# A change to a kernel

A Trainium2 kernel in raw Bass. Each change is traced through the code before it is run; then its result is given, and at the end why.

## The inputs

The reference program's inputs, by name, type and shape:

~~~text
L0_attn_x: float32 [1, 4096, 256]
L0_attn_Wq: float32 [256, 256]
L0_attn_bq: float32 [256]
L0_attn_Wk: float32 [2, 256, 256]
L0_attn_bk: float32 [2, 256]
L0_attn_Wv: float32 [2, 256, 256]
L0_attn_bv: float32 [2, 256]
L0_attn_Wo: float32 [256, 256]
L0_attn_bo: float32 [256]
L0_attn_ln_g: float32 [256]
L0_attn_ln_b: float32 [256]
L0_ffn_gate_w: float32 [256, 8]
L0_ffn_bias: float32 [8]
L0_ffn_up_w: float32 [8, 256, 1024]
L0_ffn_up_b: float32 [8, 1024]
L0_ffn_down_w: float32 [8, 1024, 256]
L0_ffn_down_b: float32 [8, 256]
L0_ffn_sw_up: float32 [256, 1024]
L0_ffn_sb_up: float32 [1024]
L0_ffn_sw_down: float32 [1024, 256]
L0_ffn_sb_down: float32 [256]
L0_c: float32 [1, 256]
L0_wmod: float32 [256, 1536]
~~~

## The kernel

This version passes the check below. Parts that the changes do not touch are left out, as marked.

~~~python
from contextlib import ExitStack
import concourse.bass as bass
from concourse import mybir
ALU = mybir.AluOpType
ACT = mybir.ActivationFunctionType
F32 = mybir.dt.float32
F32R = mybir.dt.float32r
BF16 = mybir.dt.bfloat16
U32 = mybir.dt.uint32
I32 = mybir.dt.int32
AX = mybir.AxisListType
P = 128
N, C = 4096, 256
NT = N // P
TG = 4
NG = NT // TG
CK = C // P
HEADS, D = 16, 16
KV = 2
E, TOPK = 8, 2
INNER = 4 * C
MK = INNER // P
TR = 2 * P
# ... lines 24 to 29 stand in the diff
EPS_LN, EPS = 1e-5, 1e-6
HALF = 512
# ... lines 32 to 34 left out
        self.nc, self.at = nc, start
# ... lines 36 to 43 left out
def adaln_block(nc, x, Wq, bq, Wk, bk, Wv, bv, Wo, bo, ln_g, ln_b, gate_w, gate_b, up_w, up_b,
                down_w, down_b, sw_up, sb_up, sw_down, sb_down, c, wmod, hs, shd, out):
# ... lines 46 to 56 stand in the diff
        if not isinstance(value, int):
            eng.sem_inc(waited, 1)
    def rsqrt(link, y, x, t, between=lambda n: None):
        link(nc.vector.tensor_scalar(t.bitcast(I32), x.bitcast(I32), 1, None, ALU.logical_shift_right))
        link(nc.vector.tensor_scalar(y.bitcast(I32), t.bitcast(I32), -1.0, float(0x5F3759DF), ALU.mult, ALU.add))
        for n in range(3):
            between(n)
            link(nc.vector.tensor_tensor(t, y, y, ALU.mult))
# ... lines 65 to 73 stand in the diff
    gate_a = keep("gate_a", [P, C], F32)
    scale_b = keep("scale_b", [P, C], F32)
    shift_b = keep("shift_b", [P, C], F32)
# ... lines 77 to 83 stand in the diff
    reg_e = keep("reg_e", [P, E], F32)
    etab = keep("etab", [P, ETL], I32)
# ... lines 86 to 111 left out
    bq_col = p1w("bq_col", [P, CK], F32)
    blocks = p1w("blocks", [P, P], F32)
    b1 = Map(nc, p1w.at)
# ... lines 115 to 119 left out
    ks_at = b1.at
    ks = b1("ks", [P, TG, KV * C], F32)
# ... lines 122 to 128 stand in the diff
    lnb_rows = b1("lnb_rows", [P, CK, P], F32)
    lng_col = b1("lng_col", [P, CK], F32)
# ... lines 131 to 135 left out
    mw_a = hole[0]("mw_a", [P, CK, 2 * C], F32)
# ... lines 137 to 143 left out
    wA = early("wA", [P, 2 * KV + 1, CK, C], F32)
# ... lines 145 to 152 left out
    sa_col = b1("sa_col", [P, CK], F32)
    sa_rows = b1("sa_rows", [P, CK, P], F32)
    assert b1.at <= SRAW, (b1.at, SRAW)
    N_ROW = 9
# ... lines 157 to 163 stand in the diff
        "consts", "c_silu", "c_spread", "mod_mm", "mod_ok", "wt_mm", "wa_ok", "w_hi1", "w_lo1", "kb_mm", "kb_ok",
        "qb_mm", "qb_ok", "pool0", "x_stat", "x_mv", "rs_ok", "v_mm", "v_raw", "v_eye", "v_done", "vb_mm", "vb_cp",
# ... lines 166 to 169 left out
    (xn_one, xn_ok, tp1, hi1, lo1, k_mm, k_ev, k_silu, k_sq, k_red, k_inv, k_n, g_mm, q_mm, q_silu,
     sw_hi, sw_lo) = [sem(n) for n in names]
    later = lambda g, n: not isinstance(g, int) or g >= n
# ... lines 173 to 177 left out
    with ExitStack() as mem, nc.Block() as block:
        psG = mem.enter_context(nc.psum_tensor("psG", [P, 4, HALF], F32))
# ... lines 180 to 182 left out
        def _(sp):
# ... lines 184 to 198 stand in the diff
                (gb_row[:], gate_b.partition_broadcast(P)),
# ... lines 200 to 202 left out
                (gw_raw[:], gate_w.rearrange("(k p) e -> p k e", p=P)),
# ... lines 204 to 211 stand in the diff
            sp.dma_start(sraw[:, 1].rearrange("p k n -> p (k n)").rearrange("p (k n) -> p k n", k=MK),
                         sw_down.rearrange("(k p) n -> p k n", p=P)).then_inc(ld_sh, 16)
        @block.gpsimd
        def _(pool):
            step = [0]
            def link(ins):
                step[0] += 1
                ins.then_inc(pool0, 1)
                pool.wait_ge(pool0, step[0])
            def rstd(g):
                at = slice(TG * g, TG * g + TG)
                pool.wait_ge(x_mv, TG * g + TG)
                nc.gpsimd.tensor_scalar(rs1[:, 2, at], mv1[:, at, 0], -1.0, None, ALU.mult)
                link(nc.gpsimd.tensor_scalar(rs1[:, 0, at], mv1[:, at, 1], EPS_LN, None, ALU.add))
                link(nc.gpsimd.tensor_tensor(rs1[:, 1, at], rs1[:, 0, at], expo[:, 1, 0:TG], ALU.pow))
                nc.gpsimd.tensor_tensor(rs1[:, 3, at], rs1[:, 2, at], rs1[:, 1, at], ALU.mult).then_inc(rs_ok, 1)
# ... lines 228 to 231 left out
            for k in range(CK):
                ins = nc.gpsimd.affine_select(out=eye2[:, k], in_=eye2[:, k], compare_op=ALU.not_equal, fill=1.0,
                                              base=P * k, pattern=[[-1, C]], channel_multiplier=1)
# ... lines 235 to 237 left out
            rstd(0)
# ... lines 239 to 245 stand in the diff
                                         base=0, pattern=[[-D, P // D]], channel_multiplier=1))
            link(nc.gpsimd.affine_select(out=heads[:], in_=heads[:], compare_op=ALU.is_ge, fill=0.0,
                                         base=D - 1, pattern=[[D, P // D]], channel_multiplier=-1))
            bl = blocks[:].rearrange("p (h d) -> p h d", d=D)
            link(nc.gpsimd.affine_select(out=bl, in_=one_f[:].rearrange("p (h d) -> p h d", d=D),
                                         compare_op=ALU.is_ge, fill=0.0,
# ... lines 252 to 263 stand in the diff
            nc.gpsimd.tensor_scalar(sbd_row[:], sbd_row[:], 0.1, None, ALU.mult)
            for i in range(KV):
                pool.wait_ge(v_raw, i + 1)
                nc.gpsimd.tensor_tensor(wA[:, 3 + i], wA[:, 3 + i], eye2[:], ALU.add).then_inc(v_eye, 1)
# ... lines 268 to 309 left out
        def _(act):
# ... lines 311 to 314 left out
            def normal(g, t):
                n = TG * g + t
                if t == 0:
                    act.wait_ge(rs_ok, g + 1)
                if g >= XR:
                    act.wait_ge(g_mm, TG * (g - XR) + t + 1)
                nc.scalar.activation(xn[:, g % XR, t, 0:C], X[:, n], ACT.Identity, bias=rs1[:, 3, n:n + 1],
                                     scale=rs1[:, 1, n:n + 1]).then_inc(xn_ok, 1)
# ... lines 323 to 334 left out
            for t in range(TG):
                normal(0, t)
            weight(1)
# ... lines 338 to 343 stand in the diff
                    act.wait_ge(k_n, TG * (g - 1) + t + 1)
                nc.scalar.activation(ks[:, t], kraw[:, t % 2], ACT.Silu).then_inc(k_silu, 1)
                act.wait_ge(k_silu, TG * g + t + 1)
                if g or t >= 2:
                    act.wait_ge(k_red, TG * g + t - 1)
                nc.scalar.activation(ksq[:, t % 2], ks[:, t], ACT.Square, bias=expo[:, 0, 0:1]).then_inc(k_sq, 1)
            def query(g, o):
                act.wait_ge(q_mm, CK * g + o + 1)
                nc.scalar.activation(qT[:, o, HALF * g:HALF * g + HALF], psR[:, o], ACT.Silu,
                                     bias=bq_col[:, o:o + 1]).then_inc(q_silu, 1)
            def rows():
                for i in range(2):
                    act.wait_ge(row_mm, i + 1)
                    nc.scalar.copy(rowm[:, 2 * i:2 * i + 2].rearrange("p a c -> p (a c)"), psG[:, 3 * i]
                                   ).then_inc(row_cp, 1)
            def values():
# ... lines 360 to 365 stand in the diff
                        nc.scalar.activation(wv[:, k, i * C:(i + 1) * C], wA[:, 3 + i, k], ACT.Copy,
                                             scale=s_col[:, k:k + 1]).then_inc(v_done, 1)
            def output():
                act.wait_ge(wo_mm, 1)
                nc.scalar.copy(woA[:].rearrange("p k n -> p (k n)"), psG[:, 0]).then_inc(wo_cp, 1)
                act.wait_ge(vb_mm, 1)
                nc.scalar.copy(bsum[:], psG[:, 1]).then_inc(vb_cp, 1)
                act.wait_ge(ub_mm, 1)
                nc.scalar.copy(ubias[:], psG[:, 2, 0:E * MK]).then_inc(ub_cp, 1)
                act.wait_ge(bo_mm, 1)
                nc.scalar.copy(bo_s[:], psG[:, 3, 0:C]).then_inc(bo_cp, 1)
            def project():
                act.wait_ge(wo_ga, 1)
                for k in range(CK):
                    nc.scalar.activation(woA[:, k], woA[:, k], ACT.Copy, scale=lng_col[:, k:k + 1]).then_inc(wo_ln, 1)
# ... lines 381 to 403 stand in the diff
            act.wait_ge(g_tp, 2)
            nc.scalar.copy(GT[:, 2:4].rearrange("p j k n -> p (j k n)"), psT[:, 1]).then_inc(g_tc, 1)
        @block.tensor
        def _(pe):
            pe.wait_ge(xn_one, 1)
            pe.wait_ge(c_silu, 1)
            pe.wait_ge(ld_ma, 16)
# ... lines 411 to 421 left out
            def turn(g, k):
                pe.wait_ge(xn_ok, TG * g + TG)
                if g:
                    pe.wait_ge(lo1, 2 * g - 1 + k)
                for t in range(TG):
                    mm = nc.tensor.transpose(psT[:, k, t * P:(t + 1) * P], xn[:, g % XR, t, k * P:(k + 1) * P], ident[:])
                mm.then_inc(tp1, 1)
# ... lines 429 to 435 left out
            pe.wait_ge(wa_ok, 2)
            for i in range(KV):
                for k in range(CK):
# ... lines 439 to 450 stand in the diff
                if g == 0 and t == 0:
# ... lines 452 to 493 left out
            def values():
                pe.wait_ge(ld_v, 48)
                weight(3, 1).then_inc(v_mm, 1)
                weight(4, 2).then_inc(v_mm, 1)
            def output():
# ... lines 499 to 512 left out
                for k in range(CK):
                    mm = nc.tensor.matmul(psG[:, 3, 0:C], lnb_rows[:, k], woA[:, k], start=(k == 0), stop=(k == CK - 1))
# ... lines 515 to 520 stand in the diff
                    values()
                if g == 1:
                    pe.wait_ge(vb_cp, 1)
                    pe.wait_ge(ub_cp, 1)
# ... lines 525 to 544 stand in the diff
            for j in range(4):
                pe.wait_ge(g_cp, 4)
                for k in range(CK):
                    at = (j % 2) * C + k * P
# ... lines 549 to 553 left out
            pe.wait_ge(q_silu, CK * NG - 1)
            for j in range(4):
                kv, hf = j // 2, j % 2
                for k in range(CK):
                    at = kv * C + hf * P
                    mm = nc.tensor.matmul(psR[:, 0, j * P:(j + 1) * P], GT[:, j, k], wv[:, k, at:at + P],
                                          start=(k == 0), stop=(k == CK - 1))
            mm.then_inc(s_mm, 1)
# ... lines 562 to 568 stand in the diff
                    dve.wait_ge(x_stat, n + 1)
                    nc.vector.bn_aggr(mv1[:, n], bn0[:, n]).then_inc(x_mv, 1)
            def weight(i):
# ... lines 572 to 575 left out
                nc.vector.tensor_tensor(wA[:, i], t2, eye2[:], ALU.add).then_inc(wa_ok, 1)
# ... lines 577 to 592 left out
            nc.vector.tensor_copy(sa_rows[:], psG[:, 0, 0:CK].unsqueeze(2).broadcast_to([P, CK, P])).then_inc(mod_ok, 1)
# ... lines 594 to 596 left out
            def low(g, k):
                dve.wait_ge(hi1, 2 * g + k + 1)
                nc.vector.tensor_tensor(hT[:, g % 2, 1, k], psT[:, k], f32(hT[:, g % 2, 0, k]), ALU.subtract
# ... lines 600 to 613 stand in the diff
                nc.vector.scalar_tensor_tensor(
# ... lines 615 to 618 left out
            flat = lambda t: t[:].rearrange("p t h -> p (t h)")
            def body(g, more):
# ... lines 621 to 625 left out
                def reduce(t):
                    dve.wait_ge(k_sq, TG * g + t + 1)
# ... lines 628 to 667 stand in the diff
                unit(NG - 1, t)
            dve.wait_ge(g_mm, TG * NG)
            for j in (0, 1):
                nc.vector.tensor_copy(Gs[:, j], psG[:, j, 0:C + 1]).then_inc(g_cp, 1)
# ... lines 672 to 688 left out
    b2 = Map(nc, after_q)
# ... lines 690 to 699 left out
    h2 = b2("h2", [P, 2, TG, ROW], F32)
# ... lines 701 to 714 left out
    pf = b2("pf", [P, TG, TOPK], F32)
# ... lines 716 to 732 left out
    tcmp = gej[:].rearrange("p j e -> p (j e)")[:, 0:E * NT // 2].rearrange("p (e t) -> p e t", e=E)
    tabf = b2("tabf", [P, 4, ETL], F32)
# ... lines 735 to 741 stand in the diff
    W = CK * INNER
    slot0, slot1 = Map(nc, q_at), Map(nc, phase)
# ... lines 744 to 751 stand in the diff
    down_v = down_w.rearrange("e (k p) n -> e p k n", p=P)
    def weights(sp, e):
        sp.dma_start(raw_up[:], up_v[bass.ds(e, 1)].rearrange("a p k n -> p (a k) n")).then_inc(up_in, 16)
        sp.dma_start(raw_dn[:], down_v[bass.ds(e, 1)].rearrange("a p k n -> p (a k) n")).then_inc(dn_in, 16)
    def split_hi(act, n, s):
        for i in range(2):
            wait(act, (up_in, dn_in)[i], 16 * n + 16)
# ... lines 759 to 763 left out
    def split_lo(dve, n, s):
        for i in range(2):
            src = (raw_up, raw_dn)[i][:].rearrange("p k n -> p (k n)")
            hi, lo = [(wup, wdn)[i][s][:, a].rearrange("p k n -> p (k n)") for a in range(2)]
            for h in range(2):
                at = slice(h * W // 2, (h + 1) * W // 2)
                dve.wait_ge(w_hi, 4 * n + 2 * i + h + 1)
                ins = nc.vector.tensor_tensor(lo[:, at], src[:, at], f32(hi[:, at]), ALU.subtract)
            ins.then_inc(w_ok, 1)
# ... lines 773 to 782 stand in the diff
        body(2, 0, True, True)
        with eng.Fori(1, NG // 2 - 1) as i:
# ... lines 785 to 789 left out
    with ExitStack() as mem, nc.Block() as block:
# ... lines 791 to 795 left out
        NORM, GATE, RANK, TOTAL = 0, 64, 96, 128
# ... lines 797 to 993 left out
        def _(dve):
            def body(g, q, att_on, ffn_on):
# ... lines 996 to 1004 left out
                    def link(ins):
                        n[0] += 1
                        ins.then_inc(rq_ok, 1)
                        dve.wait_ge(rq_ok, STEPS * g + n[0])
# ... lines 1009 to 1091 left out
                def choose():
# ... lines 1093 to 1105 left out
                    for k in range(TOPK):
                        last = nc.vector.tensor_tensor(wd[:, k], oh[:, k], wt[:, :, k:k + 1].broadcast_to([P, TG, E]),
# ... lines 1108 to 1114 stand in the diff
                                                 run[:].unsqueeze(1).broadcast_to([P, TG, E]), ALU.add))
                    step(nc.vector.tensor_tensor(rk[:], rk[:], reg_e[:].unsqueeze(1).broadcast_to([P, TG, E]), ALU.add))
                    step(nc.vector.tensor_tensor(run[:], psM[:, TOTAL:TOTAL + E], run[:], ALU.add))
                    for k in range(TOPK):
                        nc.vector.tensor_tensor(rk2[:], rk[:], oh[:, k], ALU.mult).then_inc(pf_ok, 1)
# ... lines 1120 to 1125 stand in the diff
                def shared_read():
                    dve.wait_ge(d_mm, MK * f + MK)
                    if later(f, 1):
                        dve.wait_ge(sh_st, 16 * f)
# ... lines 1130 to 1187 left out
            def link(ins):
                tn[0] += 1
                ins.then_inc(tb_d, 1)
                dve.wait_ge(tb_d, tn[0])
# ... lines 1192 to 1220 left out
            def table_rows():
# ... lines 1222 to 1225 left out
                link(nc.vector.scalar_tensor_tensor(tabf[:, 2], io_t[:], float(TR), tabf[:, 2], ALU.mult, ALU.add))
# ... lines 1227 to 1232 stand in the diff
                link(nc.vector.tensor_reduce(tabf[:, 0], gej[:], AX.X, ALU.add))
                nc.vector.tensor_copy(ntab[:], tabf[:, 0]).then_inc(tab_ok, 1)
            pf_ok = sem("pf_ok")
            staggered(dve, body)
        @block.gpsimd
        def _(pool):
            def body(g, q, att_on, ffn_on):
                f, r = g - 1, 1 - q
                def rstd(i):
                    wait(pool, stat2, 8 * g + TG * (i + 1))
                    nc.gpsimd.tensor_scalar(rs2[:, i, 0], mv2[:, i, :, 1], EPS_LN, None, ALU.add).then_inc(rse2, 1)
                    wait(pool, rse2, 2 * g + i + 1)
                    nc.gpsimd.tensor_tensor(rs2[:, i, 1], rs2[:, i, 0], expo[:, 1, 0:TG], ALU.pow).then_inc(rstd2, 1)
# ... lines 1246 to 1267 left out
            def link(ins):
                n[0] += 1
                ins.then_inc(tb_pool, 1)
                wait(pool, tb_pool, n[0])
            link(nc.gpsimd.iota(io_t[:], [[1, ETL]], base=0, channel_multiplier=0,
                                allow_small_or_imprecise_dtypes=True))
            link(nc.gpsimd.iota(io_k[:], [[0, E], [TR, NT // 2]], base=0, channel_multiplier=0,
                                allow_small_or_imprecise_dtypes=True))
            link(nc.gpsimd.memset(upto[:], 1.0))
# ... lines 1277 to 1288 stand in the diff
                sp.wait_ge(x_ev, 2 * f + 2)
                sp.dma_start(xr_v[:, bass.ds(TG * f, TG), :], X[:, bass.ds(TG * f, TG), :]).then_inc(x_st, 16)
            sp.wait_ge(tab_ok, 2)
            weights(sp, entry(sp, etab, 0, E - 1))
            sp.wait_ge(tb_c, 1)
            sp.wait_ge(tab_ok, 1)
# ... lines 1295 to 1308 stand in the diff
    meta = b3("meta", [P, 2, 2, META], F32)
    eT = b3("eT", [P, 2, 2, CK, TR], F32R)
    gu = b3("gu", [P, 2, 2, TR], F32)
    gTh = b3("gTh", [P, 2, MK, TR], F32R)
# ... lines 1313 to 1325 stand in the diff
    o_st = [sem(f"o_st{i}") for i in range(2)]
    m_in = [sem(f"m_in{i}") for i in range(2)]
# ... lines 1328 to 1343 left out
    FULL = N * TOPK // TR
    with ExitStack() as mem, nc.Block() as block:
# ... lines 1346 to 1349 left out
        def _(sp):
            def rows(j, u):
                row = entry(sp, rtab, j, E * REG - TR)
                if later(j, 2):
                    wait(sp, ht_mm, j - 1)
                sp.dma_start(hin[:, u], hs[bass.ds(row, TR), 0:C].rearrange("(h p) c -> p h c", p=P)
                             ).then_inc(h_in[u], 16)
            def ahead(j):
                e = entry(sp, ntab, j, E - 1)
                k = entry(sp, ktab, j, E)
# ... lines 1360 to 1382 stand in the diff
        @block.tensor
        def _(pe):
            def turn_h(j, u, i):
                pe.wait_ge(h_in[u], 16 * i + 16)
                if later(j, 1):
                    pe.wait_ge(ht_lo, j)
# ... lines 1389 to 1441 left out
        def _(act):
# ... lines 1443 to 1462 left out
            def chunks(j, u, e):
                for c in range(MC):
                    wait(act, eu_mm, MC * j + c + 1)
                    if later(j, 1) or c >= 2:
                        wait(act, eu_lo, MC * j + c - 1)
                    for m in range(2):
                        nc.scalar.activation(gu[:, c % 2, m], psU[:, c, m * TR:(m + 1) * TR], ACT.Gelu,
                                             bias=ubias[:, bass.ds(e * MK + 2 * c + m, 1)]).then_inc(eu_g, 1)
                    act.wait_ge(eu_g, MK * j + 2 * c + 2)
# ... lines 1472 to 1482 stand in the diff
            tiles(act, body)
        @block.vector
        def _(dve):
# ... lines 1486 to 1493 left out
            def low(j, u):
                dve.wait_ge(ht_hi, j + 1)
                nc.vector.tensor_tensor(eT[:, u, 1].rearrange("p k n -> p (k n)"), psH[:],
                                        f32(eT[:, u, 0].rearrange("p k n -> p (k n)")), ALU.subtract).then_inc(ht_lo, 1)
            def low_g(j, u):
                for c in range(MC):
# ... lines 1500 to 1528 stand in the diff
            def body(j, u, more, i):
# ... lines 1530 to 1538 left out
            low(0, 0)
# ... lines 1540 to 1573 stand in the diff
        "L0_attn_Wo", "L0_attn_bo", "L0_attn_ln_g", "L0_attn_ln_b", "L0_ffn_gate_w", "L0_ffn_bias",
# ... lines 1575 to 1592 left out
~~~

## The check

Each version is built for the chip and then run in the instruction-level simulator with its race detector on. The run must end, and the outputs must be finite and agree with the reference within bounds. A version can fail by a data race, a semaphore race, a deadlock, NaN or inf, wrong values, a read of memory that it has not written, or a refusal by the build. The simulator fills memory that was never written with NaN and refuses most reads of bytes that still belong to an earlier tile. The race detector takes semaphore waits and drains, with what follows from them, as order. Queue order serves between TensorE's matmuls and transposes, except in the row-tile case below; on another engine it does not order a compute instruction's write after an earlier compute instruction's read, whatever the distance. It also counts as data races, when nothing orders them, two engines on one PSUM bank and 32-partition quadrant, reads included; two matmuls from different row tiles of one tiling mode into one bank and quadrant; and two Pool instructions in which different Q7 cores both read or both write the same 16 partitions, the cores being counted from each operand's start partition. A wait on an engine's compute instruction covers its earlier compute instructions. Most reads of SBUF or PSUM bytes last written under another tensor's name are refused, padding included.

## Change 1, to the kernel above

~~~diff
--- before.py
+++ after.py
@@ -24,6 +24,7 @@
 REG = N + TR
 ET = N * TOPK // TR + E - 1
 ETL = ET + 1
+BIG = 65536
 META = 16
 ROW = C + META
 SLOT = 4 * CK * INNER
@@ -46,11 +47,12 @@
     f32 = lambda ap: ap.bitcast(F32)
     ctx = ExitStack()
     sem = lambda name: ctx.enter_context(nc.semaphore(name))
-    sx = nc.dram_tensor("sum_x", (N + 2 * P, 2 * C), F32, kind="Internal").ap()
-    sx_half = sx.rearrange("n (a c) -> (n a) c", c=C)
+    sx = nc.dram_tensor("shared_x_part", (N, 3 * C), F32, kind="Internal").ap()
+    sx_third = sx.rearrange("n (a c) -> (n a) c", c=C)
     x_v = x[0].rearrange("(p t) c -> p t c", t=NT)
-    shd_v = sx[0:N, 0:C].rearrange("(p t) c -> p t c", t=NT)
-    xr_v = sx[0:N, C:2 * C].rearrange("(p t) c -> p t c", t=NT)
+    shd_v = sx[:, 0:C].rearrange("(p t) c -> p t c", t=NT)
+    xr_v = sx[:, C:2 * C].rearrange("(p t) c -> p t c", t=NT)
+    zero_v = sx[:, 2 * C:3 * C].rearrange("(p t) c -> p t c", t=NT)
     waited = sem("waited")
     def wait(eng, semaphore, value):
         eng.wait_ge(semaphore, value)
@@ -65,9 +67,20 @@
             link(nc.vector.scalar_tensor_tensor(t, x, -0.5, t, ALU.mult, ALU.mult))
             link(nc.vector.scalar_tensor_tensor(y, t, 1.5, y, ALU.add, ALU.mult))
     RSQRT = 11
+    def inverse_norm(link, y, x, t):
+        link(nc.vector.tensor_scalar(t.bitcast(I32), x.bitcast(I32), 1, None, ALU.logical_shift_right))
+        link(nc.vector.tensor_scalar(y.bitcast(I32), t.bitcast(I32), -1.0, float(0x5F3759DF), ALU.mult, ALU.add))
+        for n in range(3):
+            link(nc.vector.tensor_tensor(t, y, y, ALU.mult))
+            link(nc.vector.scalar_tensor_tensor(t, x, -0.5, t, ALU.mult, ALU.mult))
+            if n == 2:
+                link(nc.vector.scalar_tensor_tensor(t, y, -EPS, t, ALU.mult, ALU.add))
+            link(nc.vector.scalar_tensor_tensor(y, t, 1.5, y, ALU.add, ALU.mult))
+    INVERSE = 12
     keep = Map(nc, -(-nc.sbuf_base // 64) * 64)
     ident = keep("ident", [P, P], F32)
     one_f = keep("one_f", [P, P], F32)
+    x_at = keep.at
     X = keep("X", [P, NT, C], F32)
     mv1 = keep("mv1", [P, NT, 2], F32)
     rs1 = keep("rs1", [P, 4, NT], F32)
@@ -77,7 +90,9 @@
     gate_fb = keep("gate_fb", [P, C], F32)
     bo_row = keep("bo_row", [P, C], F32)
     sbd_row = keep("sbd_row", [P, C], F32)
-    idt = keep("idt", [P, NT, 2], U32)
+    idt = keep("idt", [P, NT], U32)
+    idb = keep("idb", [P, NT, 2], F32)
+    rowf = keep("rowf", [P, ETL], F32)
     run = keep("run", [P, E], F32)
     expo = keep("expo", [P, 2, 128], F32)
     iota_e = keep("iota_e", [P, E], F32)
@@ -122,7 +137,6 @@
     ksq = b1("ksq", [P, 2, KV * C], F32)
     kn = b1("kn", [P, TG, KV * C], F32)
     kss = b1("kss", [P, TG, KV * HEADS], F32)
-    krs = b1("krs", [P, TG, KV * HEADS], F32)
     kinv = b1("kinv", [P, TG, KV * HEADS], F32)
     ktmp = b1("ktmp", [P, TG, KV * HEADS], F32)
     bn0 = b1("bn0", [P, NT, 6], F32)
@@ -157,7 +171,8 @@
     ld_c, ld_ma, ld_mb, ld_b, ld_row, ld_sh, ld_v = [sem(n) for n in (
         "ld_c", "ld_ma", "ld_mb", "ld_b", "ld_row", "ld_sh", "ld_v")]
     ld_w = [sem(f"ld_w{i}") for i in range(3)]
-    x_in = [sem(f"x_in{g}") for g in range(NG)]
+    x_in = [sem(f"x_in{g}") for g in range(5)]
+    x_of = (0, 1, 2, 3, 3, 4, 4, 4)
     (consts, c_silu, c_spread, mod_mm, mod_ok, wt_mm, wa_ok, w_hi1, w_lo1, kb_mm, kb_ok, qb_mm, qb_ok, pool0,
      x_stat, x_mv, rs_ok, v_mm, v_raw, v_eye, v_done, vb_mm, vb_cp, row_mm, row_cp, wo_mm, wo_cp, wo_ga, wo_ln, wo_hi,
      bo_mm, bo_cp, ub_mm, ub_cp, lnb_ok) = [sem(n) for n in (
@@ -184,15 +199,17 @@
             ctx.enter_context(nc.allow_non_contiguous_dma(reason="short vectors, a channel per partition"))
             mod_v = wmod.rearrange("(k p) n -> p k n", p=P)
             sp.dma_start(c_col[:], c.rearrange("a (k p) -> p (a k)", p=P)).then_inc(ld_c, 16)
+            sp.dma_start(mw_a[:], mod_v[:, :, 0:2 * C]).then_inc(ld_ma, 16)
             sp.dma_start(X[:, 0:TG], x_v[:, 0:TG]).then_inc(x_in[0], 16)
-            sp.dma_start(mw_a[:], mod_v[:, :, 0:2 * C]).then_inc(ld_ma, 16)
             sp.dma_start(bk_row[:], bk.rearrange("k c -> (k c)").partition_broadcast(P)).then_inc(ld_b, 16)
             sp.dma_start(bq_col[:], bq.rearrange("(k p) -> p k", p=P)).then_inc(ld_b, 16)
             for g in (1, 2):
-                sp.dma_start(X[:, TG * g:TG * g + TG], x_v[:, TG * g:TG * g + TG]).then_inc(x_in[g], 16)
+                sp.dma_start(X[:, TG * g:TG * g + TG], x_v[:, TG * g:TG * g + TG]).then_inc(x_in[x_of[g]], 16)
             for i, w in ((3, Wv[0]), (4, Wv[1]), (5, Wo)):
                 sp.dma_start(wnat[:, i], w.rearrange("(k p) n -> p k n", p=P)).then_inc(ld_v, 16)
             sp.dma_start(mw_b[:], mod_v[:, :, 2 * C:6 * C]).then_inc(ld_mb, 16)
+            for g in (3, 4):
+                sp.dma_start(X[:, TG * g:TG * g + TG], x_v[:, TG * g:TG * g + TG]).then_inc(x_in[x_of[g]], 16)
             for dst, src in (
                 (bv_row[:], bv.rearrange("k c -> (k c)").partition_broadcast(P)),
                 (bo_row[:], bo.partition_broadcast(P)), (sbd_row[:], sb_down.partition_broadcast(P)),
@@ -204,8 +221,8 @@
                 (ub_raw[:], up_b.rearrange("e (m p) -> (e m) p", p=P)),
             ):
                 sp.dma_start(dst, src).then_inc(ld_row, 16)
-            for g in range(3, NG):
-                sp.dma_start(X[:, TG * g:TG * g + TG], x_v[:, TG * g:TG * g + TG]).then_inc(x_in[g], 16)
+            for g in range(5, NG):
+                sp.dma_start(X[:, TG * g:TG * g + TG], x_v[:, TG * g:TG * g + TG]).then_inc(x_in[x_of[g]], 16)
             sp.wait_ge(wo_mm, 1)
             sp.wait_ge(v_done, 2 * KV + 1)
             sp.dma_start(sraw[:, 0], sw_up.rearrange("(k p) n -> p k n", p=P)).then_inc(ld_sh, 16)
@@ -239,7 +256,6 @@
             nc.gpsimd.memset(one_b[:], 1.0)
             link(nc.gpsimd.memset(one_f[:], 1.0))
             nc.gpsimd.memset(run[:], 0.0)
-            rstd(1)
             link(nc.gpsimd.affine_select(out=tri[:], in_=one_b[:], compare_op=ALU.is_gt, fill=0.0, base=0,
                                          pattern=[[1, P]], channel_multiplier=-1))
             link(nc.gpsimd.affine_select(out=heads[:], in_=one_f[:, :P // D], compare_op=ALU.is_ge, fill=0.0,
@@ -252,12 +268,16 @@
                                          base=0, pattern=[[-D, P // D], [0, D]], channel_multiplier=1))
             link(nc.gpsimd.affine_select(out=bl, in_=bl, compare_op=ALU.is_ge, fill=0.0,
                                          base=D - 1, pattern=[[D, P // D], [0, D]], channel_multiplier=-1))
-            link(nc.gpsimd.iota(idt[:, :, 0:1], [[1, NT], [0, 1]], base=0, channel_multiplier=NT))
-            link(nc.gpsimd.iota(idt[:, :, 1:2], [[2, NT], [0, 1]], base=0, channel_multiplier=2 * NT))
+            link(nc.gpsimd.iota(idt[:], [[1, NT]], base=0, channel_multiplier=NT))
+            link(nc.gpsimd.iota(idb[:, :, 0:1], [[1, NT], [0, 1]], base=BIG, channel_multiplier=NT,
+                                allow_small_or_imprecise_dtypes=True))
+            link(nc.gpsimd.iota(idb[:, :, 1:2], [[3, NT], [0, 1]], base=2, channel_multiplier=3 * NT,
+                                allow_small_or_imprecise_dtypes=True))
             link(nc.gpsimd.iota(iota_e[:], [[1, E]], base=0, channel_multiplier=0,
                                 allow_small_or_imprecise_dtypes=True))
             link(nc.gpsimd.iota(reg_e[:], [[REG, E]], base=0, channel_multiplier=0,
                                 allow_small_or_imprecise_dtypes=True))
+            rstd(1)
             pool.wait_ge(ld_row, 16 * N_ROW)
             link(nc.gpsimd.tensor_copy(gw[:, 0], gw_raw[:]))
             nc.gpsimd.tensor_tensor(gw[:, 1], gw_raw[:], f32(gw[:, 0]), ALU.subtract)
@@ -338,6 +358,8 @@
             weight(2)
             high(0, 0)
             high(0, 1)
+            for t in range(TG):
+                normal(1, t)
             def key(g, t):
                 act.wait_ge(k_ev, TG * g + t + 1)
                 if g:
@@ -360,6 +382,7 @@
                 for i in range(KV):
                     act.wait_ge(v_mm, i + 1)
                     nc.scalar.copy(wA[:, 3 + i].rearrange("p k n -> p (k n)"), psG[:, 1 + i]).then_inc(v_raw, 1)
+            def scale_values():
                 for i in range(KV):
                     act.wait_ge(v_eye, i + 1)
                     for k in range(CK):
@@ -381,23 +404,26 @@
                 act.wait_ge(wo_ln, CK)
                 nc.scalar.copy(wo[:, 0], woA[:]).then_inc(wo_hi, 1)
             for g in range(NG):
-                more = g + 1 < NG
-                for t in range(TG):
-                    key(g, t)
-                    if more:
-                        normal(g + 1, t)
-                    if g == 0 and t == 1:
-                        rows()
-                        values()
-                    if g == 0 and t == 2:
-                        output()
-                    if g == 1 and t == 2:
-                        project()
-                query(g, 0)
-                if more:
+                key(g, 0)
+                key(g, 1)
+                if g == 0:
+                    rows()
+                    values()
+                if g + 1 < NG:
                     high(g + 1, 0)
                     high(g + 1, 1)
+                key(g, 2)
+                key(g, 3)
+                if g == 1:
+                    scale_values()
+                    project()
+                query(g, 0)
+                if g == 0:
+                    output()
                 query(g, 1)
+                if g + 2 < NG:
+                    for t in range(TG):
+                        normal(g + 2, t)
             for j in (2, 3):
                 act.wait_ge(g_mm, TG * NG)
                 nc.scalar.copy(Gs[:, j], psG[:, j, 0:C + 1]).then_inc(g_cp, 1)
@@ -439,12 +465,13 @@
                     mm = nc.tensor.matmul(psR[:, 1, i * C:(i + 1) * C], sa_rows[:, k], wA[:, i, k],
                                           start=(k == 0), stop=(k == CK - 1))
             mm.then_inc(kb_mm, 1)
-            pe.wait_ge(wa_ok, 3)
-            for o in range(CK):
-                for k in range(CK):
-                    mm = nc.tensor.matmul(psG[:, 0, 8 + o:9 + o], wA[:, 2, k, o * P:(o + 1) * P], sa_col[:, k:k + 1],
-                                          start=(k == 0), stop=(k == CK - 1))
-            mm.then_inc(qb_mm, 1)
+            def query_bias():
+                pe.wait_ge(wa_ok, 3)
+                for o in range(CK):
+                    for k in range(CK):
+                        mm = nc.tensor.matmul(psG[:, 0, 8 + o:9 + o], wA[:, 2, k, o * P:(o + 1) * P], sa_col[:, k:k + 1],
+                                              start=(k == 0), stop=(k == CK - 1))
+                mm.then_inc(qb_mm, 1)
             def keys(g, t):
                 if t == 0:
                     pe.wait_ge(lo1, 2 * g + 2)
@@ -515,6 +542,8 @@
                 mm.then_inc(bo_mm, 1)
             for g in range(NG):
                 keys(g, 0)
+                if g == 0:
+                    query_bias()
                 keys(g, 1)
                 if g == 0:
                     rows()
@@ -525,20 +554,20 @@
                     pe.wait_ge(bo_cp, 1)
                 if g:
                     sums(g - 1, 0)
+                if g + 1 < NG:
+                    turn(g + 1, 0)
+                    turn(g + 1, 1)
                 keys(g, 2)
-                if g == 0:
-                    output()
                 if g:
                     sums(g - 1, 1)
                 keys(g, 3)
                 if g:
                     sums(g - 1, 2)
                 queries(g, 0)
+                if g == 0:
+                    output()
                 if g:
                     sums(g - 1, 3)
-                if g + 1 < NG:
-                    turn(g + 1, 0)
-                    turn(g + 1, 1)
                 queries(g, 1)
             for t in range(TG):
                 sums(NG - 1, t)
@@ -562,7 +591,7 @@
         @block.vector
         def _(dve):
             def statistics(g):
-                dve.wait_ge(x_in[g], 16)
+                dve.wait_ge(x_in[x_of[g]], 16 * x_of.count(x_of[g]))
                 for n in range(TG * g, TG * g + TG):
                     nc.vector.bn_stats(bn0[:, n], X[:, n]).then_inc(x_stat, 1)
                 for n in range(TG * g, TG * g + TG):
@@ -600,14 +629,12 @@
                                         ).then_inc(lo1, 1)
             low(0, 0)
             low(0, 1)
+            statistics(1)
             dve.wait_ge(ld_b, 32)
             dve.wait_ge(kb_mm, 1)
             nc.vector.tensor_tensor(bk_row[:], psR[:, 1], bk_row[:], ALU.add).then_inc(kb_ok, 1)
             rest(2)
-            dve.wait_ge(qb_mm, 1)
-            nc.vector.tensor_tensor(bq_col[:], psG[:, 0, 8:8 + CK], bq_col[:], ALU.add).then_inc(qb_ok, 1)
             dve.wait_ge(kb_ok, 1)
-            statistics(1)
             def unit(f, t):
                 if f:
                     dve.wait_ge(g_mm, TG * (f - 1) + t + 1)
@@ -628,40 +655,41 @@
                     nc.vector.tensor_reduce(kss[:, t], ksq[:, t % 2].rearrange("p (h d) -> p h d", d=D),
                                             AX.X, ALU.add).then_inc(k_red, 1)
                 n = [0]
-                STEPS = RSQRT + 2
                 def link(ins):
                     n[0] += 1
                     ins.then_inc(k_inv, 1)
-                    dve.wait_ge(k_inv, STEPS * g + n[0])
-                def between(n):
-                    if more and n >= 1:
-                        low(g + 1, n - 1)
+                    dve.wait_ge(k_inv, INVERSE * g + n[0])
                 evac(0)
                 if g:
                     unit(g - 1, 0)
+                else:
+                    dve.wait_ge(qb_mm, 1)
+                    nc.vector.tensor_tensor(bq_col[:], psG[:, 0, 8:8 + CK], bq_col[:], ALU.add).then_inc(qb_ok, 1)
                 evac(1)
                 if g:
                     unit(g - 1, 1)
                     unit(g - 1, 2)
                 if g == 0:
+                    statistics(2)
                     dve.wait_ge(ld_row, 16 * N_ROW)
                     nc.vector.tensor_copy(lnb_rows[:], lnb_col[:].unsqueeze(2).broadcast_to([P, CK, P])
                                           ).then_inc(lnb_ok, 1)
+                reduce(0)
                 evac(2)
                 if g:
                     unit(g - 1, 3)
-                reduce(0)
+                if more:
+                    low(g + 1, 0)
+                    low(g + 1, 1)
+                reduce(1)
                 evac(3)
-                reduce(1)
-                if g + 2 < NG:
-                    statistics(g + 2)
                 reduce(2)
                 reduce(3)
                 dve.wait_ge(k_red, TG * g + TG)
-                rsqrt(link, flat(krs), flat(kss), flat(ktmp), between)
-                link(nc.vector.tensor_scalar(flat(kss), flat(krs), -EPS, 1.0, ALU.mult, ALU.add))
-                link(nc.vector.tensor_tensor(flat(kinv), flat(krs), flat(kss), ALU.mult))
-                assert n[0] == STEPS
+                inverse_norm(link, flat(kinv), flat(kss), flat(ktmp))
+                assert n[0] == INVERSE
+                if g + 3 < NG:
+                    statistics(g + 3)
             for g in range(NG):
                 body(g, g + 1 < NG)
             for t in range(TG):
@@ -735,7 +763,7 @@
     pari = b2("pari", [P, ETL], I32)
     padf = b2("padf", [P, E], F32)
     padt = b2("padt", [P, E], I32)
-    prow = b2("prow", [P, 2, ROW], F32)
+    prow = b2("prow", [P, ROW], F32)
     raw = Map(nc, SRAW)
     raw_up = raw("raw_up", [P, CK, INNER], F32)
     raw_dn = raw("raw_dn", [P, MK, C], F32)
@@ -744,8 +772,8 @@
     wup = [m(f"wup{i}", [P, 2, CK, INNER], F32R) for i, m in enumerate((slot0, slot1))]
     wdn = [m(f"wdn{i}", [P, 2, MK, C], F32R) for i, m in enumerate((slot0, slot1))]
     assert b2.at <= SRAW, (b2.at, SRAW)
-    tb_c, tb_d, tb_pool, tab_ok, pad_st, db_in, end_st, up_in, dn_in, w_hi, w_ok = [sem(n) for n in (
-        "tb_c", "tb_d", "tb_pool", "tab_ok", "pad_st", "db_in", "end_st", "up_in", "dn_in", "w_hi", "w_ok")]
+    tb_c, tb_d, tb_pool, tab_ok, pad_st, db_in, up_in, dn_in, w_hi, w_ok = [sem(n) for n in (
+        "tb_c", "tb_d", "tb_pool", "tab_ok", "pad_st", "db_in", "up_in", "dn_in", "w_hi", "w_ok")]
     def entry(eng, table, j, most):
         return eng.value_load(table[0:1, bass.ds(j, 1)], min_val=0, max_val=most)
     up_v = up_w.rearrange("e (k p) n -> e p k n", p=P)
@@ -773,10 +801,10 @@
     names = ("q_pre", "nm_mm", "nm_ev", "rq_ok", "o_mm", "o_ev", "stat2", "self2", "rse2",
              "rstd2", "zo_ok", "tz_mm", "tz_hi", "tz_lo", "xb_ok", "a_mm", "x_ev", "z2_ok", "h2_set", "h2_ok",
              "th_mm", "th_hi", "th_lo", "gt_row", "gt_cp", "gt_mm", "gt_ev", "gt_sc", "rt_dve", "rt_oh", "rt_mm", "pos_ok",
-             "scat", "u_mm", "u_g", "u_hi", "u_lo", "d_mm", "sh_ev", "sh_st", "x_st")
+             "scat", "u_mm", "u_g", "u_hi", "u_lo", "d_mm", "sh_ev", "sh_st", "x_st", "zero_st")
     (q_pre, nm_mm, nm_ev, rq_ok, o_mm, o_ev, stat2, self2, rse2, rstd2, zo_ok, tz_mm, tz_hi,
      tz_lo, xb_ok, a_mm, x_ev, z2_ok, h2_set, h2_ok, th_mm, th_hi, th_lo, gt_row, gt_cp, gt_mm, gt_ev, gt_sc, rt_dve, rt_oh,
-     rt_mm, pos_ok, scat, u_mm, u_g, u_hi, u_lo, d_mm, sh_ev, sh_st, x_st) = [sem(n) for n in names]
+     rt_mm, pos_ok, scat, u_mm, u_g, u_hi, u_lo, d_mm, sh_ev, sh_st, x_st, zero_st) = [sem(n) for n in names]
     def staggered(eng, body):
         body(0, 0, True, False)
         body(1, 1, True, True)
@@ -1108,7 +1136,8 @@
                                                        ALU.mult)
                     step(last)
                     nc.vector.tensor_tensor(h2[:, r, :, C + 1:C + 1 + E], wd[:, 0], wd[:, 1], ALU.add)
-                    nc.vector.tensor_copy(h2[:, r, :, C:C + E + 2:E + 1].bitcast(U32), idt[:, bass.ds(TG * f, TG)])
+                    nc.vector.tensor_copy(h2[:, r, :, C:C + 1].bitcast(U32), idt[:, bass.ds(TG * f, TG)].unsqueeze(2))
+                    nc.vector.tensor_copy(h2[:, r, :, C + E + 1:C + E + 3], idb[:, bass.ds(TG * f, TG)])
                 def place():
                     dve.wait_ge(rt_mm, f + 1)
                     step(nc.vector.tensor_tensor(rk[:], psM[:, RANK:RANK + TG * E].rearrange("p (t e) -> p t e", e=E),
@@ -1120,6 +1149,7 @@
                         dve.wait_ge(pf_ok, 2 * TOPK * f + 2 * k + 1)
                         nc.vector.tensor_reduce(pf[:, :, k], rk2[:], AX.X, ALU.add).then_inc(pf_ok, 1)
                         dve.wait_ge(pf_ok, 2 * TOPK * f + 2 * k + 2)
+                    nc.vector.tensor_tensor(h2[:, r, :, C + E + 3:C + E + 4], pf[:, :, 0:1], pf[:, :, 1:2], ALU.max)
                     step(nc.vector.tensor_copy(post[:, r], pf[:]))
                     assert n[0] == ROUTE
                     nc.vector.sem_inc(pos_ok, 1)
@@ -1227,6 +1257,7 @@
                 link(nc.vector.tensor_scalar(tabf[:, 3], gecm[:, :, E - 1], -1.0, 1.0, ALU.mult, ALU.add))
                 link(nc.vector.tensor_tensor(tabf[:, 2], tabf[:, 2], tabf[:, 3], ALU.mult))
                 nc.vector.tensor_copy(rtab[:], tabf[:, 2])
+                nc.vector.tensor_copy(rowf[:], tabf[:, 2])
                 link(nc.vector.tensor_tensor(gej[:], io_t[:].unsqueeze(2).broadcast_to([P, ETL, E]), per_tile(tbeg[:]),
                                              ALU.is_equal))
                 link(nc.vector.tensor_tensor(gej[:], gej[:], per_tile(nxt[:]), ALU.mult))
@@ -1277,12 +1308,15 @@
             link(nc.gpsimd.affine_select(out=upto[:], in_=upto[:], compare_op=ALU.is_ge, fill=0.0, base=0,
                                          pattern=[[1, E], [-1, E]], channel_multiplier=0))
             link(nc.gpsimd.memset(prow[:], 0.0))
-            link(nc.gpsimd.iota(prow[:, :, C:C + 1].bitcast(U32), [[P, 2], [0, 1]], base=N, channel_multiplier=1))
-            nc.gpsimd.iota(prow[:, :, C + E + 1:C + E + 2].bitcast(U32), [[2 * P, 2], [0, 1]], base=2 * N,
-                           channel_multiplier=2).then_inc(tb_c, 1)
+            link(nc.gpsimd.memset(prow[:, C + E + 1:C + E + 3], float(BIG)))
+            nc.gpsimd.memset(prow[:, C + E + 3:C + E + 4], 2.0 * BIG).then_inc(tb_c, 1)
             staggered(pool, body)
         @block.sync
         def _(sp):
+            sp.wait_ge(tb_c, 1)
+            for g in range(NG):
+                sp.dma_start(zero_v[:, TG * g:TG * g + TG, :], prow[:, 0:C].unsqueeze(1).broadcast_to([P, TG, C])
+                             ).then_inc(zero_st, 16)
             for f in range(NG - 1):
                 sp.wait_ge(sh_ev, 2 * f + 2)
                 sp.dma_start(shd_v[:, bass.ds(TG * f, TG), :], sh[:]).then_inc(sh_st, 16)
@@ -1295,14 +1329,12 @@
             for e in range(E):
                 row = entry(sp, padt, e, E * REG - TR)
                 sp.dma_start(hs[bass.ds(row, TR), :].rearrange("(h p) c -> p h c", p=P),
-                              prow[:]).then_inc(pad_st, 16)
-            for a in range(2):
-                sp.dma_start(sx[N:N + 2 * P, a * C:(a + 1) * C].rearrange("(h p) c -> p h c", p=P), prow[:, :, 0:C]
-                             ).then_inc(end_st, 16)
+                              prow[:].unsqueeze(1).broadcast_to([P, 2, ROW])).then_inc(pad_st, 16)
             sp.wait_ge(x_ev, 2 * NG)
             sp.dma_start(xr_v[:, TG * (NG - 1):NT, :], X[:, TG * (NG - 1):NT, :]).then_inc(x_st, 16)
             sp.wait_ge(sh_st, 16 * NG)
             sp.wait_ge(x_st, 16 * NG)
+            sp.wait_ge(zero_st, 16 * NG)
     b3 = Map(nc, after_q)
     dbias = b3("dbias", [P, E, C], F32)
     hin = b3("hin", [P, 2, 2, C], F32)
@@ -1313,13 +1345,22 @@
     gTl = b3("gTl", [P, 2, MK, TR], F32R)
     yc = b3("yc", [P, 2, C], F32)
     ys = b3("ys", [P, 2, 2, C], F32)
-    gx = b3("gx", [P, 2, 2, 2 * C], F32)
-    fin = b3("fin", [P, 2, 2, C], F32)
+    bx = Map(nc, x_at)
+    gx = bx("gx", [P, 2, 2, 3 * C], F32)
+    fin = bx("fin", [P, 2, 2, C], F32)
+    bs = bx("bs", [P, 2, C], F32)
+    sm = bx("sm", [P, 2, C], F32)
     top = b3("top", [P, 2, 2], F32)
+    iota_h = b3("iota_h", [P, 2], F32)
+    own = b3("own", [P, 2], F32)
+    sec = b3("sec", [P, 2], F32)
+    widx = b3("widx", [P, 2, 2], U32)
+    oidx = b3("oidx", [P, 2, 2], U32)
     assert b3.at <= SRAW, (b3.at, SRAW)
     names = ("ht_mm", "ht_hi", "ht_lo", "eu_mm", "eu_g", "eu_hi", "eu_lo",
-             "ey_mm", "ey_ev", "y_ok", "f_c", "f_s", "f_ok")
-    (ht_mm, ht_hi, ht_lo, eu_mm, eu_g, eu_hi, eu_lo, ey_mm, ey_ev, y_ok, f_c, f_s, f_ok) = [sem(n) for n in names]
+             "ey_mm", "ey_ev", "y_ok", "s_ok", "b_ok", "ix_c", "ix_ok", "io_ok", "f_c", "f_s", "f_ok")
+    (ht_mm, ht_hi, ht_lo, eu_mm, eu_g, eu_hi, eu_lo, ey_mm, ey_ev, y_ok, s_ok, b_ok, ix_c, ix_ok, io_ok, f_c, f_s,
+     f_ok) = [sem(n) for n in names]
     h_in = [sem(f"h_in{i}") for i in range(2)]
     g_in = [sem(f"g_in{i}") for i in range(2)]
     w_st = [sem(f"w_st{i}") for i in range(2)]
@@ -1360,23 +1401,24 @@
                 with sp.If_ne(sp.to_reg(e), 0):
                     wait(sp, w_ok, 2 * k + 2)
                     weights(sp, e)
-            def tails(j, u, i):
+            def tails(j, u):
                 row = entry(sp, rtab, j, E * REG - TR)
                 if later(j, 2):
-                    wait(sp, w_st[u], 32 * i)
-                    wait(sp, o_st[u], 32 * i)
+                    wait(sp, y_ok, 2 * j - 2)
+                    wait(sp, s_ok, 2 * j - 2)
                 sp.dma_start(meta[:, u], hs[bass.ds(row, TR), C:ROW].rearrange("(h p) c -> p h c", p=P)
                              ).then_inc(m_in[u], 16)
             def body(j, u, more, i):
                 if more:
                     rows(j + 2, u)
-                tails(j, u, i)
+                    tails(j + 1, 1 - u)
                 if more:
                     ahead(j + 1)
             sp.wait_ge(scat, 16 * TG * TOPK * NG)
             sp.wait_ge(pad_st, 16 * E)
             rows(0, 0)
             rows(1, 1)
+            tails(0, 0)
             sp.dma_start(dbias[:], down_b.partition_broadcast(P)).then_inc(db_in, 16)
             ahead(0)
             tiles(sp, body)
@@ -1472,11 +1514,20 @@
                     if later(j, 2):
                         act.wait_ge(ey_mm, j - 1)
                     nc.scalar.copy(gTh[:, u, 2 * c:2 * c + 2], gu[:, c % 2]).then_inc(eu_hi, 1)
+            def part_out(j, u, i):
+                e = entry(act, etab, j, E - 1)
+                wait(act, ey_ev, j + 1)
+                if later(j, 2):
+                    wait(act, w_st[u], 32 * i)
+                for h in range(2):
+                    nc.scalar.activation(ys[:, u, h], yc[:, h], ACT.Copy, scale=meta[:, u, h, bass.ds(e + 1, 1)]
+                                         ).then_inc(y_ok, 1)
             def body(j, u, more, i):
                 ahead(j)
                 if more:
                     gelu(j + 1, 1 - u)
                     high(j + 2, u)
+                part_out(j, u, i)
             high(0, 0)
             gelu(0, 0)
             high(1, 1)
@@ -1500,29 +1551,48 @@
                     dve.wait_ge(eu_hi, MC * j + c + 1)
                     nc.vector.tensor_tensor(gTl[:, u, 2 * c:2 * c + 2], gu[:, c % 2],
                                             f32(gTh[:, u, 2 * c:2 * c + 2]), ALU.subtract).then_inc(eu_lo, 1)
+            def targets(j, u, i):
+                wait(dve, m_in[u], 16 * i + 16)
+                if later(j, 2):
+                    wait(dve, w_st[u], 32 * i)
+                    wait(dve, o_st[u], 32 * i)
+                tok, third, hi = [meta[:, u, :, n:n + 1].rearrange("p h a -> p (h a)") for n in (E + 1, E + 2, E + 3)]
+                nc.vector.tensor_scalar(own[:], iota_h[:], rowf[:, bass.ds(j, 1)], None, ALU.add).then_inc(ix_c, 1)
+                wait(dve, ix_c, 2 * j + 1)
+                nc.vector.tensor_tensor(sec[:], own[:], hi, ALU.is_equal).then_inc(ix_c, 1)
+                wait(dve, ix_c, 2 * j + 2)
+                nc.vector.scalar_tensor_tensor(widx[:, u], sec[:], float(BIG), third, ALU.mult, ALU.add).then_inc(ix_ok, 1)
+                nc.vector.scalar_tensor_tensor(oidx[:, u], sec[:], -float(BIG), tok, ALU.mult, ALU.add).then_inc(ix_ok, 1)
+            def base(j, u, i):
+                wait(dve, g_in[u], 32 * i + 32)
+                if later(j, 1):
+                    wait(dve, s_ok, 2 * j)
+                nc.vector.tensor_tensor(bs[:], gx[:, u, :, 2 * C:3 * C], gx[:, u, :, 0:C], ALU.add).then_inc(b_ok, 1)
             def result(j, u, i):
                 e = entry(dve, etab, j, E - 1)
+                targets(j, u, i)
+                base(j, u, i)
                 wait(dve, ey_mm, j + 1)
                 if later(j, 1):
                     wait(dve, y_ok, 2 * j)
                 nc.vector.tensor_tensor(yc[:], psE[:, u].rearrange("p (h c) -> p h c", c=C),
                                         dbias[:, bass.ds(e, 1), :].broadcast_to([P, 2, C]), ALU.add).then_inc(ey_ev, 1)
                 wait(dve, ey_ev, j + 1)
-                wait(dve, m_in[u], 16 * i + 16)
-                wait(dve, g_in[u], 32 * i + 32)
+                wait(dve, b_ok, j + 1)
+                if later(j, 1):
+                    wait(dve, f_s, 2 * j)
                 for h in range(2):
-                    nc.vector.scalar_tensor_tensor(ys[:, u, h], yc[:, h],
-                                                   meta[:, u, h, bass.ds(e + 1, 1)], gx[:, u, h, 0:C],
-                                                   ALU.mult, ALU.add).then_inc(y_ok, 1)
-                wait(dve, y_ok, 2 * j + 2)
-                nc.vector.tensor_reduce(top[:, 0], ys[:, u], AX.X, ALU.max, apply_absolute_value=True).then_inc(f_c, 1)
+                    nc.vector.scalar_tensor_tensor(sm[:, h], yc[:, h], meta[:, u, h, bass.ds(e + 1, 1)], bs[:, h],
+                                                   ALU.mult, ALU.add).then_inc(s_ok, 1)
+                wait(dve, s_ok, 2 * j + 2)
+                nc.vector.tensor_reduce(top[:, 0], sm[:], AX.X, ALU.max, apply_absolute_value=True).then_inc(f_c, 1)
                 wait(dve, f_c, 3 * j + 1)
                 nc.vector.tensor_scalar(top[:, 0], top[:, 0], EPS, None, ALU.add).then_inc(f_c, 1)
                 wait(dve, f_c, 3 * j + 2)
                 nc.vector.reciprocal(top[:, 1], top[:, 0]).then_inc(f_c, 1)
                 wait(dve, f_c, 3 * j + 3)
                 for h in range(2):
-                    nc.vector.scalar_tensor_tensor(fin[:, u, h], ys[:, u, h], top[:, 1, h:h + 1], gate_fb[:],
+                    nc.vector.scalar_tensor_tensor(fin[:, u, h], sm[:, h], top[:, 1, h:h + 1], gate_fb[:],
                                                    ALU.mult, ALU.mult).then_inc(f_s, 1)
                 wait(dve, f_s, 2 * j + 2)
                 nc.vector.tensor_tensor(fin[:, u], fin[:, u], gx[:, u, :, C:2 * C], ALU.add).then_inc(f_ok, 1)
@@ -1540,34 +1610,43 @@
             low_g(0, 0)
             low(1, 1)
             dve.wait_ge(db_in, 16)
+            dve.wait_ge(io_ok, 1)
             tiles(dve, body)
         @block.gpsimd
         def _(pool):
-            def row(u, h, col):
-                return bass.IndirectOffsetOnAxis(ap=meta[:, u, h, col:col + 1].bitcast(U32), axis=0)
             def gather(j, u, i):
                 wait(pool, m_in[u], 16 * i + 16)
+                if later(j, 2):
+                    wait(pool, f_ok, j - 1)
                 if later(j, 1):
                     wait(pool, w_st[1 - u], 32 * i + 32 * u)
                 for h in range(2):
-                    nc.gpsimd.indirect_dma_start(out=gx[:, u, h], out_offset=None, in_=sx[:, :],
-                                                 in_offset=row(u, h, 0)).then_inc(g_in[u], 16)
+                    token = bass.IndirectOffsetOnAxis(ap=meta[:, u, h, 0:1].bitcast(U32), axis=0)
+                    nc.gpsimd.indirect_dma_start(out=gx[:, u, h], out_offset=None, in_=sx[:, :], in_offset=token
+                                                 ).then_inc(g_in[u], 16)
             def body(j, u, more, i):
-                gather(j, u, i)
+                if isinstance(j, int) and j >= FULL:
+                    gather(j, u, i)
+                wait(pool, ix_ok, 2 * j + 2)
                 wait(pool, y_ok, 2 * j + 2)
+                wait(pool, g_in[u], 32 * i + 32)
                 for h in range(2):
-                    nc.gpsimd.indirect_dma_start(out=sx_half[:, :], out_offset=row(u, h, E + 1), in_=ys[:, u, h],
-                                                 in_offset=None).then_inc(w_st[u], 16)
+                    first = bass.IndirectOffsetOnAxis(ap=widx[:, u, h:h + 1], axis=0)
+                    nc.gpsimd.indirect_dma_start(out=sx_third[:, :], out_offset=first, in_=ys[:, u, h], in_offset=None,
+                                                 bounds_check=3 * N - 1, oob_is_err=False).then_inc(w_st[u], 16)
+                if not isinstance(j, int) or j + 1 < FULL:
+                    gather(j + 1, 1 - u, i + u)
                 wait(pool, f_ok, j + 1)
-                if later(j, 1):
-                    wait(pool, o_st[1 - u], 32 * i + 32 * u)
                 for h in range(2):
-                    nc.gpsimd.indirect_dma_start(out=out[0], out_offset=row(u, h, 0), in_=fin[:, u, h], in_offset=None,
+                    token = bass.IndirectOffsetOnAxis(ap=oidx[:, u, h:h + 1], axis=0)
+                    nc.gpsimd.indirect_dma_start(out=out[0], out_offset=token, in_=fin[:, u, h], in_offset=None,
                                                  bounds_check=N - 1, oob_is_err=False).then_inc(o_st[u], 16)
                 if isinstance(j, int) and j >= FULL - 2:
                     wait(pool, w_st[u], 32 * i + 32)
                     wait(pool, o_st[u], 32 * i + 32)
-            pool.wait_ge(end_st, 32)
+            nc.gpsimd.iota(iota_h[:], [[P, 2]], base=0, channel_multiplier=1,
+                           allow_small_or_imprecise_dtypes=True).then_inc(io_ok, 1)
+            gather(0, 0, 0)
             tiles(pool, body)
     ctx.close()
 _INS = ["L0_attn_x", "L0_attn_Wq", "L0_attn_bq", "L0_attn_Wk", "L0_attn_bk", "L0_attn_Wv", "L0_attn_bv",
~~~

### Trace

**Step 1, the hunks.**
- `sx` becomes (N, 3C): shared, residual, part. It gains `zero_v`.
- `inverse_norm` is new with `INVERSE = 12`; `krs` goes.
- `idt` shrinks. `idb`, `rowf` and `x_at` appear.
- `x_in` has five semaphores, and the loads are reordered.
- Pool: `rstd(1)` moves after the iotas.
- Act, PE and DVE phase 1: `normal` runs two groups ahead, `turn` earlier, `query_bias` after `keys(0, 0)`, `scale_values` in g = 1, `output` after `queries(0, 0)`.
- Block 2: new columns of `h2`, one-row `prow`, zero stores under `zero_st`; `end_st` goes.
- Block 3: `gx`, `fin`, `bs`, `sm` lie over X; `tails` one tile ahead; `part_out` on Act; `targets` and `base` on DVE; new scatters.

**Step 2, arithmetic of `inverse_norm`.** Two seed links plus three rounds of three plus one give 12, which matches `INVERSE`. The last round forms y(1.5 - 0.5xy² - EPS·y), which for converged y is y(1 - EPS·y), the old pair of operations. `kinv` is now written early: does `unit(g-1, 3)` still read it? The first link writes `ktmp` and is waited on, and that wait covers every earlier DVE instruction. No overlap.

**Step 3, loads.** `x_of` gives groups 3 and 4 one semaphore (wait 32), groups 5 to 7 another (wait 48). Each wait is the full total, so partial increments of two DMAs cannot pass it.

**Step 4, phase 1 cycles.** Middle trip g = 1.
- Act: `key(1,0)`, `key(1,1)`, `high(2)`. `high` needs `turn(2)` on PE after `keys(1,1)` and `sums(0,0)`. `sums(0,0)` needs `unit(0,0)`, placed after `evac(0)`. That is reachable.
- DVE: `reduce(0)` needs `key(1,0)`; `evac(2)`; `low(2,*)` needs `high(2)`, which Act has before `key(1,2)`. `key(1,2)` needs `k_red` 5, given by `reduce(0)`. `key(1,3)` needs `k_red` 6, given by `reduce(1)`, before `evac(3)`.
- `turn(2,k)` waits `lo1` 3 + k, so `low(1,k)` has left psT. `hT` is safe since `tp1` of `turn(2)` follows `queries(0,1)` on PE.
- First trip: `normal(1)` waits `rs_ok` 2. `statistics(1)` follows `low(0,1)`, which needs only `high(0,1)`, already issued.
- Last trips: `normal(g+2)` stops at g = 5, `statistics(g+3)` at g = 4.

**Step 5, does `normal(g+2)` block?** It waits `g_mm` TG·(g+2-XR)+t+1. With XR = 3 and g = 1 that is `sums(0,t)`, which PE issues before `queries(1,1)`; Act has already waited on that in `query(1,1)`. With XR = 2 it would need `sums(1,3)`, behind `unit(1,3)` and `reduce(0)` of the next trip, which needs Act: a deadlock. The definition of XR is left out. The code writes two-deep rings as literal `g % 2` and `t % 2`, so a named depth hints at another number, but this does not prove it.

**Step 6, `query_bias`.** It writes `psG[:, 0, 8:10]`; DVE reads it after `evac(0)`, which needs only `keys(0,0)`. The PE wait on `qb_ok` stands in lines left out. If in `rows` or `queries` it comes later, and nothing cycles; in `keys(0,0)` it would cycle. The printed kb sum lies in `psR[:, 1]`, which makes `kb_ok` a plausible wait in `keys` for g = 0. Not settled by print. Likewise the waits of PE `output` are unseen; Act's `output` comes before `query(0,1)`, matching PE's order. `v_done` still gets its four increments for SP.

**Step 7, table rows.** Meta column E+1 holds BIG + token, E+2 holds 3·token + 2, E+3 the larger position. All are below 2^24. `rk2` sums to the row in `hs`; `own` is 128h + p + `rowf[j]`, the row loaded by "(h p)". Thus `sec` is 1 on the later copy: `widx` exceeds 12287 there and is dropped, and `oidx` becomes the token. On the first copy `oidx` is BIG + token and is dropped. Pad rows hold BIG, BIG and 2·BIG, so both drop; their gather index is 0, a written row. `max` reads `pf` after the last `pf_ok` wait, and the following `step` stands between it and `pos_ok`.

**Step 8, part zeros.** `prow[:, 0:C]` is memset and linked before `tb_c`; SP waits `tb_c` 1, stores eight groups and waits `zero_st` 128 at the end. Nothing in `sx` is read unwritten.

**Step 9, X region.** `gx` 12288 + `fin` 4096 + `bs` 2048 + `sm` 2048 bytes is 20480, inside X's 32768. The last store of X is awaited through `x_st`. Each is written under its new name before its first read.

**Step 10, block 3 reuse, j = 0, 1, 2.**
- `tails(2, 0)`, issued in body 1, waits `y_ok` 2 and `s_ok` 2; the latter follows `targets` and the `g_in` wait, so all readers of `meta[:, 0]` are done. Act reads `meta` after `ey_ev`, which follows the DVE `m_in` wait.
- `gather(2)` in Pool body 1 (u = 1, i = 0) waits `f_ok` 1 and `w_st[1]` 32: scatter 1 has landed before the gather, and `gx[:, 0]` is free.
- `yc` and `bs`: DVE waits `s_ok` 2j, and for `yc` also `y_ok` 2j. `sm` and `top` wait `f_s` 2j. `sec` is rewritten after `b_ok` j was awaited, which covers the earlier `widx` and `oidx` operations.
- `ys[:, u]` waits `w_st[u]` 32i; `widx` the same; `oidx` waits `o_st[u]` 32i.

**Step 11, removed `o_st[1 - u]` wait.** Can two output scatters meet? Only the later copy of a token writes `out`, once, so rows are disjoint. The two `h` scatters of one tile were already unordered.

**Step 12, ends.** Body FULL - 1 = 31 skips `gather(32)`, and body 32 does its own, waiting `w_st[1]` 512. `tails(j+1)` is under `more`; Act's `gelu(j+1)` is under the same flag, so the flag must hold whenever a next tile exists. Act in body j runs `part_out(j)` last; DVE's `result(j)` needs only `part_out(j-1)`. No cycle.

**Step 13, operands.** The `Copy` with a [P, 1] scale is a legal ACTIVATE, since the Trainium skill's ScalarE page takes scale as a per-partition pointer. `rowf[:, ds(j, 1)]` is an fp32 pointer scalar. Merging "p h a -> p (h a)" with a of size 1 is a strided [P, 2]; no printed line refuses it.

**Step 14, weighing.** No printed line gives a failure. The open risk is a deadlock through XR or hidden PE waits. The riskiest new access is the gather of a part that an earlier tile scattered; `wait(pool, w_st[1 - u], 32 * i + 32 * u)` closes it. The forecast is a pass.

Verdict before the run: it passes the check (chance of passing: 75 in 100).

### Result

The version failed with a semaphore race.

~~~text
SemaphoreRace: The program ends on core 0 but no engine of the core is ordered after these semaphore increments. Wait for each on core 0 before the program ends (a plain Pool drain also waits for Pool's own DMAs):
  semaphore $252 m_in0: SP (I-6872) (incremented it to 288)
~~~

## Trying a fix

SP's increment of `m_in0` to 288 is never waited on. Each `tails` load adds 16, so 288 is the eighteenth load on buffer 0: tile 34. The change issues `tails(j + 1, 1 - u)` in body j under `more`, so body 33 issued it. `targets` and `gather` wait on `m_in` only for tiles whose own body or guarded prefetch runs. `FULL` is 32 and `ET` is 39; `tiles` is left out, but bodies from `FULL` on likely run only for tiles that exist, and here likely ended at 33. The flag `more` does not know that. A `tails` load must therefore be issued early only for a tile certain to run, or be waited for even when its tile is skipped. Pool's gathers already split this way at `FULL`; `tails` should do the same, rather than gain a wait for an unused load.

~~~diff
--- before.py
+++ after.py
@@ -1412,4 +1412,7 @@
                 if more:
                     rows(j + 2, u)
+                if isinstance(j, int) and j >= FULL:
+                    tails(j, u)
+                if not isinstance(j, int) or j + 1 < FULL:
                     tails(j + 1, 1 - u)
                 if more:
~~~

Tiles up to 31 keep their early `tails`; body 31 loads nothing ahead, and each later body loads its own tile, which its DVE and Pool bodies wait for. Counts stay 16 per tile. `tails(j, u)` waits for `y_ok` and `s_ok` 2j - 2, supplied by tiles up to j - 2, so no cycle appears. The remaining risk is the hidden `tiles`, should its symbolic j reach `FULL`, or a fault after this check; the gather's identical split makes the first unlikely. Chance of passing: 88 in 100.

The patched version passed the check.

The run confirms that no `m_in` increment is left unordered; the patched version was not run on a chip. The patch cures the fault and gives up early `tails` loads for tiles from 32 on. The forecast's "body 31 loads nothing ahead" is too wide: under `more` it still calls `rows(j + 2, u)` and `ahead(j + 1)`. That bodies past 31 are conditional was a guess at `tiles`, left out; the pass agrees with it.

## Why change 1 failed

The rule comes from the message: some engine must be ordered after every DMA's increment by the time the program ends. Before the change, `tails(j, u, i)` stood in its own tile's body, so a skipped tile skipped its load together with the waits on it.

On a chip the stray load fills a `meta` slot nobody reads. Whether its late increment would upset a following run is not settled by the code or the skill pages.

The trace in hindsight. Step 12 went wrong. It noted that "Body FULL - 1 = 31 skips `gather(32)`, and body 32 does its own", then tested `tails(j+1)` in one direction only: "the flag must hold whenever a next tile exists". The converse, that a next tile runs whenever the flag holds, was assumed.

The printed code hinted at the gap, though `tiles` is left out. Pool also waits out its own scatters from `FULL - 2` on, which covers both slots if the program stops after any tile from `FULL - 1` on. SP's `if more:` has no such limit. Another prefetch in that hunk, `rows(j + 2, u)`, stood under `more` before, and Act's `gelu(j + 1, 1 - u)` and `high(j + 2, u)` stand under it too; for tiles from `FULL` on, `tails` had its printed waits only in the next tile's own body.

Step 14 carried the miss on: it named as "the open risk" only "a deadlock through XR or hidden PE waits". Step 6's count of `v_done` is short: the four increments are those of `scale_values`, while SP waits for `2 * KV + 1`, which is five, so one more must come from lines left out. That did not cause the failure.

Step 5's conditional deadlock did not come about: the failing run reached the end of the program, and the patched version passed. The recounted sums of steps 9 and 10 hold.

To carry over. When a DMA is issued ahead for work that may be skipped, check that some engine is still ordered after its semaphore increment by the end of the program when that work is skipped. A sibling prefetch with a narrower guard can show the limit.
